# A change to a kernel

A Trainium2 kernel in raw Bass. Each change is traced through the code before it is run; then its result is given, and at the end why.

## The inputs

From the reference program:

~~~python
kernel_name = 'mk_gnn_preln_d4_gnn_r8_35d8ca'
~~~

The reference program's inputs, by name, type and shape:

~~~text
x: float32 [12500, 64]
src: int32 [212500]
dst: int32 [212500]
edge_attr_32: float32 [212500, 32]
L0_gnn_Wh: float32 [4, 64, 64]
L0_gnn_weight: float32 [256, 64]
L1_gnn_W: float32 [64, 128]
L1_gnn_b: float32 [64]
L2_gnn_W1: float32 [64, 128]
L2_gnn_as1: float32 [8, 16]
L2_gnn_ad1: float32 [8, 16]
L2_gnn_b1: float32 [128]
L2_gnn_W2: float32 [128, 128]
L2_gnn_as2: float32 [8, 16]
L2_gnn_ad2: float32 [8, 16]
L2_gnn_b2: float32 [128]
L2_gnn_W3: float32 [128, 64]
L2_gnn_as3: float32 [1, 64]
L2_gnn_ad3: float32 [1, 64]
L2_gnn_b3: float32 [64]
L2_gnn_Wp: float32 [64, 64]
L2_gnn_bp: float32 [64]
L3_gnn_u: float32 [64]
L3_gnn_W1a: float32 [96, 128]
L3_gnn_b1a: float32 [128]
L3_gnn_W1b: float32 [128, 128]
L3_gnn_b1b: float32 [128]
L3_gnn_W1c: float32 [128, 64]
L3_gnn_b1c: float32 [64]
L3_gnn_W2a: float32 [129, 128]
L3_gnn_b2a: float32 [128]
L3_gnn_W2b: float32 [128, 64]
L3_gnn_b2b: float32 [64]
~~~

## The kernel

This version passes the check below. Parts that the changes do not touch are left out, as marked.

~~~python
from contextlib import ExitStack
import numpy as np
import concourse.bass as bass
from concourse import mybir
F32 = mybir.dt.float32
BF16 = mybir.dt.bfloat16
I32 = mybir.dt.int32
ALU = mybir.AluOpType
ACT = mybir.ActivationFunctionType
AX = mybir.AxisListType
P = 128
N = 12500
# ... lines 13 to 15 left out
NT = -(-N // P)
NP = NT * P
GT = 16
GROUP = GT * P
NG = -(-E // (4 * GROUP)) * 4
IT = NG // 2
T = NG * GT
EP = T * P
TB = T // P
HEADS, CH = 8, 16
H0 = 4
BIG = 1.0e38
# ... lines 28 to 31 left out
QUADS = GT // QT
BANK = 512
CHUNK = NT // 7
CHUNKS = [slice(t, t + CHUNK) for t in range(0, NT, CHUNK)]
G4 = range(4)
B2 = range(2)
TURNS = NG // len(G4)
REAL = [min(GT, max(0, -(-E // P) - ((TURNS - 1) * len(G4) + k) * GT)) for k in G4]
assert T % P == 0 and QT * DE == P and NT % CHUNK == 0 and N < P * P
class Tally:
    def __init__(self, ph, name, per_turn=0, inc=1, ahead=0):
        self.sem, self.per_turn, self.inc, self.ahead = ph.sem(name), per_turn, inc, ahead
    def at(self, it, n):
        return it * (self.per_turn * self.inc) + (n * self.inc + self.ahead)
# ... lines 46 to 51 left out
class Phase:
# ... lines 53 to 57 left out
    def sb(self, name, shape, dt=F32):
        return self.stack.enter_context(self.nc.sbuf_tensor(f"{self.name}_{name}", shape, dt))
    def ps(self, name, shape, dt=F32):
        return self.stack.enter_context(self.nc.psum_tensor(f"{self.name}_{name}", shape, dt))
# ... lines 62 to 68 left out
    def run(self, sync=None, gpsimd=None, scalar=None, tensor=None, vector=None, keep=False, when=None):
# ... lines 70 to 88 left out
def scatter(e, table, index, rows, bound=None):
    kw = {} if bound is None else dict(bounds_check=bound, oob_is_err=False)
    return e.indirect_dma_start(table, bass.IndirectOffsetOnAxis(ap=index, axis=0), rows, None, **kw)
def over(ap, n):
    return ap.unsqueeze(len(ap.shape)).to_broadcast([*ap.shape, n])
# ... lines 94 to 106 left out
    buf, turn = k % len(G4), k // len(G4)
# ... lines 108 to 122 left out
def by_head(a, heads):
    return a.rearrange("p t (h c) -> p t h c", h=heads)
class Kernel:
    def __init__(self, nc, ins, out):
        self.nc, self.ins, self.out = nc, ins, out
        self.top = ExitStack()
    def sb(self, name, shape, dt=F32):
        return self.top.enter_context(self.nc.sbuf_tensor(name, shape, dt))
# ... lines 131 to 135 left out
        self.ident = self.sb("ident", [P, P])
# ... lines 137 to 153 left out
        ph = Phase(self.nc, "const")
        iota_i = ph.sb("iota_i", [P, P], I32)
        part_i = ph.sb("part_i", [P, 1], I32)
        filled, numbered = (ph.sem(k) for k in ("filled", "numbered"))
# ... lines 158 to 174 left out
        ph.run(gpsimd=gpsimd, vector=vector)
# ... lines 176 to 182 left out
        both = ph.ps("d_ps", [P, BANK])
        ps, off_ps = both[:, 0:P], both[:, P:P + 1]
        loaded = [Tally(ph, f"d_loaded{k}", 1, 16) for k in B2]
# ... lines 186 to 188 left out
        summed = Tally(ph, "d_summed", 2 * QUADS, ahead=2)
        set_up, opened, scanned, offsets, ve = (ph.sem(k) for k in ("d_set_up", "d_opened", "d_scanned", "d_offsets", "d_ve"))
# ... lines 191 to 240 left out
        ph = Phase(self.nc, "e0")
        U = len(G4) * QUADS
        source, out_v = by_group(self.pairs_d), by_group(out)
        ends_v = last.rearrange("a (g t) c -> g a t c", t=GT)
        rows = self.edge_rows
        key = [ph.sb(f"key{k}", [P, GT]) for k in G4]
        got = [ph.sb(f"got{k}", [P, GT, D]) for k in G4]
        equal = [ph.sb(f"equal{k}", [P, GT, P]) for k in B2]
        outs = [ph.sb(f"outs{k}", [P, GT, D]) for k in B2]
        ps_key = [ph.ps(f"ps_key{k}", [P, QT, P]) for k in B2]
        ps_sum = [ph.ps(f"ps_sum{k}", [P, QT, P]) for k in B2]
        loaded = [Tally(ph, f"loaded{k}", 1, 16) for k in G4]
        gathered = [Tally(ph, f"gathered{k}", 1, 16 * GT) for k in G4]
        stored = [Tally(ph, f"stored{k}", 2, 48, ahead=16) for k in B2]
        keyed = Tally(ph, "keyed", len(G4))
        spread = Tally(ph, "spread", U)
        equaled = Tally(ph, "equaled", U, ahead=2)
        summed = Tally(ph, "summed", U, ahead=U)
# ... lines 259 to 276 left out
        equal_b = [ph.sb(f"equal_b{k}", [P, GT, P], BF16) for k in B2]
# ... lines 278 to 301 left out
        ve, scanned, offsets, tables_made, tables_out, tables_in = (
            ph.sem(k) for k in ("ve", "scanned", "offsets", "tables_made", "tables_out", "tables_in"))
# ... lines 304 to 311 left out
        def at(q):
            return q // QUADS, slice((q % QUADS) * QT, (q % QUADS + 1) * QT)
# ... lines 314 to 521 left out
            def sums(it, q):
                k, tiles = at(q)
                e.wait_ge(gathered[k].sem, arrived(gathered, it, k))
                e.wait_ge(equaled.sem, equaled.at(it, q + 1))
                e.wait_ge(copied.sem, copied.at(it, q - 1))
                for i in range(QT):
                    t = tiles.start + i
                    last_i = e.matmul(ps_sum[q % 2][:, i, 0:D], equal[k % 2][:, t, :], got[k][:, t, :], start=True, stop=True)
                last_i.then_inc(summed.sem, 1)
# ... lines 531 to 551 left out
        ph.run(sync=sync, gpsimd=gpsimd, vector=vector, scalar=scalar, tensor=tensor)
    def sort(self):
        ph = Phase(self.nc, "sort0")
# ... lines 555 to 574 left out
        U = 2 * GT
        loaded = [Tally(ph, f"loaded{k}", 1, 48) for k in B2]
        ints = Tally(ph, "ints", 4)
        split = Tally(ph, "split", 2)
        filled = Tally(ph, "filled", 2, ahead=2)
# ... lines 580 to 731 left out
        ph.run(sync=sync, vector=vector, tensor=tensor, scalar=scalar, gpsimd=gpsimd, when=self.unsorted)
    def sort_rows(self):
        ph = Phase(self.nc, "sort1")
        n4 = len(G4)
        U = n4 * QUADS
# ... lines 737 to 742 left out
        value = [ph.sb(f"value{k}", [P, GT, 3 * D], BF16) for k in G4]
        rows = [ph.sb(f"rows{k}", [P, GT, 1 + D]) for k in G4]
# ... lines 745 to 748 left out
        before = ph.sb("before", [P, QT, P])
# ... lines 750 to 760 left out
        loaded = [Tally(ph, f"loaded{k}", 1, 16) for k in G4]
        brought = [Tally(ph, f"brought{k}", 1, 32) for k in G4]
# ... lines 763 to 781 left out
        spread = SpreadStarts(self, ph, 1, self.own_rows, self.values1, "own")
        def at(q):
            k, i = divmod(q, QUADS)
            return k, range(i * QT, (i + 1) * QT)
# ... lines 786 to 972 left out
        ph.run(sync=sync, vector=vector, tensor=tensor, scalar=scalar, gpsimd=gpsimd)
        self.own_kept.stack.close()
    def carried_pass(self, values, out, last):
        ph = Phase(self.nc, "e1")
# ... lines 977 to 980 left out
        n4 = len(G4)
        U = n4 * QUADS
        CUTS = 8
        rows_v, values_v, out_v = by_group(self.sorted_rows), by_group(values), by_group(out)
        ends_v = last.rearrange("a (g t) c -> g a t c", t=GT)
        rows = [ph.sb(f"rows{k}", [P, GT, 1 + D]) for k in G4]
        value = [ph.sb(f"value{k}", [P, GT, 3 * D], BF16) for k in G4]
        equal = [ph.sb(f"equal{k}", [P, QT, P], BF16) for k in range(U)]
        cut = [ph.sb(f"cut{k}", [P, 3, QT, D], BF16) for k in range(CUTS)]
        rest = [ph.sb(f"rest{k}", [P, QT, D]) for k in G4]
        outs = [ph.sb(f"outs{k}", [P, GT, D]) for k in G4]
# ... lines 992 to 994 left out
        loaded = [Tally(ph, f"loaded{k}", 1, 32) for k in G4]
        stored = [Tally(ph, f"stored{k}", 1, 48, ahead=48) for k in G4]
        spread = Tally(ph, "spread", U)
        equaled = Tally(ph, "equaled", U, ahead=n4)
        fills = Tally(ph, "fills", U, ahead=U)
        added = Tally(ph, "added", U, ahead=2)
# ... lines 1001 to 1006 left out
        summed = Tally(ph, "summed", U, ahead=U)
# ... lines 1008 to 1023 left out
        def sync(e):
# ... lines 1025 to 1042 left out
            with e.Fori(0, TURNS - 1) as it:
# ... lines 1044 to 1046 left out
            for k in G4:
                store(TURNS - 1, k)
            for k in G4:
                e.wait_ge(stored[k].sem, stored[k].at(0, TURNS))
        def tensor(e):
            def spread_keys(it, q):
                k, tiles, turn = place(q)
                if q % QUADS == 0:
                    e.wait_ge(loaded[k].sem, loaded[k].at(it, 1 + turn))
                e.wait_ge(equaled.sem, equaled.at(it, q + 1 - n4))
                for i in range(QT):
                    last_i = e.transpose(ps_key[q % 4][:, i, :], rows[k][:, tiles.start + i, 0:1].to_broadcast([P, P]), self.ident[:, :])
                last_i.then_inc(spread.sem, 1)
            def spread_rows(it, q):
                k, tiles, _ = place(q)
                e.wait_ge(equaled.sem, equaled.at(it, q + 1))
                e.wait_ge(added.sem, added.at(it, q - 1))
                for i in range(QT):
                    for a in range(3):
                        last_i = e.matmul(ps_fill[q % 2][:, i, 0:D], equal[q % U][:, i, :], value[k][:, tiles.start + i, a * D:(a + 1) * D],
                                          start=a == 0, stop=a == 2)
                last_i.then_inc(fills.sem, 1)
            def sums(it, q):
                e.wait_ge(cut_3.sem, cut_3.at(it, q + 1))
                e.wait_ge(copied.sem, copied.at(it, q - 1))
                for i in range(QT):
                    for a in range(3):
                        last_i = e.matmul(ps_sum[q % 2][:, i, 0:D], equal[q % U][:, i, :], cut[q % CUTS][:, a, i, :],
                                          start=a == 0, stop=a == 2)
                last_i.then_inc(summed.sem, 1)
            e.sem_inc(fills.sem, fills.ahead)
            e.sem_inc(summed.sem, summed.ahead)
            stepped(e, (8, spread_keys), (6, spread_rows), (0, sums))
        def vector(e):
            def compare(it, q):
                k, tiles, _ = place(q)
                e.wait_ge(spread.sem, spread.at(it, q + 1))
                e.wait_ge(summed.sem, summed.at(it, q + 1 - U))
                e.tensor_tensor(equal[q % U][:, :, :], ps_key[q % 4][:, :, :], over(rows[k][:, tiles, 0], P), ALU.is_equal).then_inc(equaled.sem, 1)
            def add(it, q):
                k, tiles, _ = place(q)
                e.wait_ge(fills.sem, fills.at(it, q + 1))
                e.tensor_tensor(rows[k][:, tiles, 1:], ps_fill[q % 2][:, :, 0:D], rows[k][:, tiles, 1:], ALU.add).then_inc(added.sem, 1)
            def even_rests(it, q):
                if q % 2 == 0:
# ... lines 1092 to 1094 left out
                    e.scalar_tensor_tensor(rest[q % 4][:, :, :], rows[k][:, tiles, 1:], 0.0, cut[q % CUTS][:, 0],
                                           ALU.max, ALU.subtract).then_inc(less_even.sem, 1)
# ... lines 1097 to 1099 left out
            e.sem_inc(added.sem, added.ahead)
# ... lines 1101 to 1103 left out
        def scalar(e):
            def first_part(it, q):
                k, tiles, _ = place(q)
                e.wait_ge(added.sem, added.at(it, q + 1))
                e.wait_ge(summed.sem, summed.at(it, q + 1 - CUTS))
                if q % 2:
                    e.wait_ge(cut_3.sem, cut_3.at(it, q + 1 - n4))
                    e.activation(rest[q % 4][:, :, :], rows[k][:, tiles, 1:], ACT.Relu).then_inc(relued.sem, 1)
                e.activation(cut[q % CUTS][:, 0], rows[k][:, tiles, 1:], ACT.Relu).then_inc(cut_1.sem, 1)
            def second_part(it, q):
                less = less_odd if q % 2 else less_even
                e.wait_ge(less.sem, less.at(it, q // 2 + 1))
                e.activation(cut[q % CUTS][:, 1], rest[q % 4][:, :, :], ACT.Copy).then_inc(cut_2.sem, 1)
            def copy_sums(it, q):
                k, tiles, _ = place(q)
                e.wait_ge(summed.sem, summed.at(it, q + 1))
                e.wait_ge(stored[k].sem, stored[k].at(it, 0))
                e.activation(outs[k][:, tiles, :], ps_sum[q % 2][:, :, 0:D], ACT.Copy).then_inc(copied.sem, 1)
# ... lines 1122 to 1126 left out
        def gpsimd(e):
            def odd_rests(it, q):
                if q % 2:
                    e.wait_ge(relued.sem, relued.at(it, q // 2 + 1))
                    e.wait_ge(cut_1.sem, cut_1.at(it, q + 1))
                    e.tensor_tensor(rest[q % 4][:, :, :], rest[q % 4][:, :, :], cut[q % CUTS][:, 0], ALU.subtract).then_inc(less_odd.sem, 1)
            def third_part(it, q):
                e.wait_ge(cut_2.sem, cut_2.at(it, q + 1))
                e.tensor_tensor(cut[q % CUTS][:, 2], rest[q % 4][:, :, :], cut[q % CUTS][:, 1], ALU.subtract).then_inc(cut_3.sem, 1)
            e.wait_ge(group_known, 1)
            tiles_in.gpsimd(e)
            e.sem_inc(cut_3.sem, cut_3.ahead)
            stepped(e, (3, odd_rests), (1, third_part))
        ph.run(sync=sync, tensor=tensor, vector=vector, scalar=scalar, gpsimd=gpsimd)
    def gat_pass(self, name, table, out, last, values, heads, ch):
        ph = Phase(self.nc, name)
        U = len(G4) * QUADS
        HF = heads * ch
        FG, FO = HF + heads, HF + 2 * heads
        source = by_group(self.pairs_d)
# ... lines 1147 to 1153 stand in the diff
        outs = [ph.sb(f"outs{k}", [P, GT, FO]) for k in B2]
        PW = 256 if FG > P else P
        ps_sum = [ph.ps(f"ps_sum{k}", [P, QT, PW]) for k in B2]
        loaded = [Tally(ph, f"loaded{k}", 1, 16) for k in G4]
# ... lines 1158 to 1164 stand in the diff
        turns = ph.sem("turns")
        value = [ph.sb(f"value{k}", [P, GT, HEADS]) for k in G4]
        values_v = by_group(values)
        W = GT * heads
# ... lines 1169 to 1196 stand in the diff
        def buf(k):
            return k % len(G4)
        def at(q):
            return q // QUADS, slice((q % QUADS) * QT, (q % QUADS + 1) * QT)
        def quad(k, i):
            return k * QUADS + i
        def by_tile(a):
            return a.rearrange("p (t h) -> p t h", h=heads)
        def sync(e):
            def bring_value(g, k):
                e.dma_start(value[k][:, :, :], values_v[g, :, :, :].rearrange("g p t c -> (g p) t c")).then_inc(loaded[k].sem, 16)
            def bring_equal(g, k):
                e.dma_start(equal_b[k][:, :, :], equal_v[g, :, :, :].rearrange("g p t c -> (g p) t c")).then_inc(brought[k].sem, 16)
            for k in G4:
                e.sem_inc(rows_in[k].sem, 16)
            for k in G4:
                bring_value(bass.ds(k, 1), k)
                bring_equal(bass.ds(k, 1), k)
# ... lines 1215 to 1228 stand in the diff
        def gpsimd(e):
            def group(it, k, tiles):
                e.wait_ge(rows_in[k].sem, rows_in[k].at(it, 1))
                for t in range(tiles):
                    if t % QT == 0:
                        e.wait_ge(summed.sem, summed.at(it, (k + 1) * QUADS - U + t // QT))
                        e.sem_inc(turns, 1)
                    gather(e, got[k][:, t, :], table[:, :], rows[k][:, t, 1:2]).then_inc(gathered[k].sem, 16)
            with e.Fori(0, TURNS - 1) as it:
                for k in G4:
# ... lines 1239 to 1252 stand in the diff
                t = tiles.start + i
                last_i = e.matmul(ps_sum[q % 2][:, i, 0:FG], equal[q % 4][:, i, :], got[k][:, t, :], start=True, stop=True)
            last_i.then_inc(summed.sem, 1)
        def act_copy(e, it, q):
            k, tiles = at(q)
            e.wait_ge(summed.sem, summed.at(it, q + 1))
            e.wait_ge(stored[k % 2].sem, stored[k % 2].at(it, k // 2))
            e.activation(outs[k % 2][:, tiles, 0:FG], ps_sum[q % 2][:, :, 0:FG], ACT.Copy).then_inc(copied.sem, 1)
            if q % QUADS == QUADS - 1:
                e.wait_ge(copied.sem, copied.at(it, q + 1))
                e.wait_ge(m_kept.sem, m_kept.at(it, k + 1))
                g = bass.ds(it * len(G4) + k, 1)
                e.dma_start(out_v[g, :, :, :].rearrange("g p t c -> (g p) t c"), outs[k % 2][:, :, :]).then_inc(stored[k % 2].sem, 16)
                for a in B2:
                    e.dma_start(ends_v[g, a, :, :], outs[k % 2][a * (P - 1):a * (P - 1) + 1, :, :]).then_inc(stored[k % 2].sem, 16)
        def pe_stage(e, it, new, mid, old):
# ... lines 1269 to 1348 stand in the diff
            e.wait_ge(summed.sem, summed.at(it, q - 3))
            e.activation(equal[q % 4][:, :, :], equal_b[buf(k)][:, tiles, :], ACT.Copy).then_inc(equaled.sem, 1)
        def act_stage(e, it, new, mid, old):
            def copy_and_equal(i):
                if old is not None:
# ... lines 1354 to 1373 stand in the diff
            with e.Fori(0, TURNS - 1) as it:
                for k in G4:
                    stage(e, it, k + 2, k + 1, k)
            for k in G4:
                left = [g if g < n4 else None for g in (k + 2, k + 1, k)]
                stage(e, TURNS - 1, *left)
# ... lines 1380 to 1394 stand in the diff
                e.sem_inc(stored[k].sem, stored[k].ahead)
# ... lines 1396 to 1401 stand in the diff
        ph.run(sync=sync, gpsimd=gpsimd, tensor=tensor, vector=vector, scalar=scalar)
    def attr_pass(self, name, table, out, last, weights, own_weights):
        ph = Phase(self.nc, name)
        n4, H = len(G4), 2 * D
        U = n4 * QUADS
        source, out_v, attrs_v, equal_v = (by_group(a) for a in (self.pairs_d, out, self.attr_d, self.equal_d))
        ends_v = last.rearrange("a (g t) c -> g a t c", t=GT)
        w_attr, bias_a, w_mid, b_rows, one_rows = weights
        w_own, w_right, w_left, w_c_t, w_join, bias_e = own_weights
# ... lines 1411 to 1415 left out
        rows = self.edge_rows
        got = [ph.sb(f"got{k}", [P, GT, H]) for k in G4]
        attrs = [ph.sb(f"attrs{k}", [P, GT, DE]) for k in G4]
        equal_b = [ph.sb(f"equal_b{k}", [P, GT, P], BF16) for k in G4]
        equal = [ph.sb(f"equal{k}", [P, GT, P]) for k in B2]
        outs = [ph.sb(f"outs{k}", [P, GT, H]) for k in B2]
# ... lines 1422 to 1425 left out
        loaded = [Tally(ph, f"loaded{k}", 1, 16) for k in G4]
        brought = [Tally(ph, f"brought{k}", 1, 32) for k in G4]
# ... lines 1428 to 1434 left out
        message = Tally(ph, "message", U, ahead=2)
        equaled = Tally(ph, "equaled", U, ahead=U)
        summed = Tally(ph, "summed", U, ahead=U)
        copied = Tally(ph, "copied", U, ahead=2)
        turns = ph.sem("turns")
        def at(q):
            k, i = divmod(q, QUADS)
            return k, slice(i * QT, (i + 1) * QT)
        def sync(e):
            def bring_attrs(g, k):
                e.dma_start(attrs[k][:, :, :], attrs_v[g, :, :, :].rearrange("g p t c -> (g p) t c")).then_inc(brought[k].sem, 16)
            def bring_equal(g, k):
                e.dma_start(equal_b[k][:, :, :], equal_v[g, :, :, :].rearrange("g p t c -> (g p) t c")).then_inc(brought[k].sem, 16)
            for k in G4:
                e.sem_inc(loaded[k].sem, 16)
# ... lines 1450 to 1453 left out
            with e.Fori(0, TURNS - 1) as it:
                for k in G4:
                    g = bass.ds(it * n4 + (n4 + k), 1)
                    e.wait_ge(gathered[k].sem, gathered[k].at(it, 1))
                    e.dma_start(rows[k][:, :, :], source[g, :, :, :].rearrange("g p t c -> (g p) t c")).then_inc(loaded[k].sem, 16)
# ... lines 1459 to 1462 left out
        def gpsimd(e):
            def group(it, k, tiles):
                e.wait_ge(loaded[k].sem, loaded[k].at(it, 1))
                for t in range(tiles):
                    if t % QT == 0:
                        e.wait_ge(summed.sem, summed.at(it, (k + 1) * QUADS - U + t // QT))
                        e.sem_inc(turns, 1)
                    gather(e, got[k][:, t, :], table[:, :], rows[k][:, t, 1:2]).then_inc(gathered[k].sem, 16)
            with e.Fori(0, TURNS - 1) as it:
                for k in G4:
                    group(it, k, GT)
            for k in G4:
                group(TURNS - 1, k, REAL[k])
        def pe_own_turn(e, b):
# ... lines 1477 to 1479 left out
            for t in range(ts.start, ts.stop):
                last_i = e.transpose(ps_first[b % 2][0:K2, t - ts.start, :], self.feat[:, t, 0:K2], self.ident[:, :])
            last_i.then_inc(own_up, 1)
        def pe_own(e, b):
# ... lines 1484 to 1487 left out
            for i in range(ts.stop - ts.start):
                last_i = e.matmul(ps_second[b % 2][:, i, :], h_t[b % 4][0:K2, i, :], w_own[:, :], start=True, stop=True)
            last_i.then_inc(own_made, 1)
        def act_own(e, b):
# ... lines 1492 to 1495 left out
            e.activation(h_t[b % 4][0:K2, 0:n, :], ps_first[b % 2][0:K2, 0:n, :], ACT.Copy).then_inc(own_down, 1)
# ... lines 1497 to 1500 left out
        def pe_attr(e, it, q):
            k, tiles = at(q)
            e.wait_ge(brought[k % n4].sem, brought[k % n4].at(it, 1 + k // n4))
            e.wait_ge(attr_down.sem, attr_down.at(it, q - 1))
            e.transpose(ps_at[q % 2][:, 0:P], attrs[k % n4][:, tiles, :].rearrange("p t f -> p (t f)"), self.ident[:, :]).then_inc(attr_up.sem, 1)
        def pe_first(e, it, q):
# ... lines 1507 to 1510 left out
            for i in range(QT):
                e.transpose(ps_first[q % 2][:, i, :], got[k % n4][:, tiles.start + i, :], self.ident[:, :])
                last_i = e.matmul(ps_first[q % 2][:, i, :], w_attr[:, i, :], attr_t[q % 4][:, :], start=False, stop=True,
                                  skip_group_check=True)
            last_i.then_inc(first.sem, 1)
        def pe_second(e, it, q):
# ... lines 1517 to 1519 left out
            for i in range(QT):
                last_i = e.matmul(ps_second[q % 2][:, i, :], h_t[q % 4][:, i, :], w_mid[:, :], start=False, stop=True,
                                  skip_group_check=True)
            last_i.then_inc(second.sem, 1)
        def pe_sum(e, it, q):
# ... lines 1525 to 1528 left out
            for i in range(QT):
                t = tiles.start + i
                last_i = e.matmul(ps_sum[q % 2][:, i, :], equal[k % 2][:, t, :], got[k % n4][:, t, :], start=True, stop=True)
# ... lines 1532 to 1616 left out
        ph.run(sync=sync, gpsimd=gpsimd, tensor=tensor, vector=vector, scalar=scalar)
    def finish_sums(self, name, s, out, last, FO, heads=0):
        HF = FO - 2 * heads
        ph = Phase(self.nc, name)
        rows = ph.sb("rows", [P, TB, FO])
        patch = ph.sb("patch", [P, TB, FO])
        acc_t = ph.sb("acc_t", [P, T])
        run = ph.sb("run", [P, T + 1])
        ps = [ph.ps(f"ps{k}", [P, QT, P]) for k in range(8)]
        link = self.links[:, s, :]
        loaded, patch_in, turned, kept, ve, scanned, patched, patch_out = (
            ph.sem(k) for k in ("loaded", "patch_in", "turned", "kept", "ve", "scanned", "patched", "patch_out"))
        quads = [(b0, min(QT, TB - b0)) for b0 in range(0, TB, QT)]
        NQ = len(quads)
        if heads:
            H = slice(0, heads)
            ch = HF // heads
# ... lines 1634 to 1638 left out
            picked, maxed, less, exped, summed, m_up, m_in, s_up, s_in, wide, used = (ph.sem(k) for k in (
                "picked", "maxed", "less", "exped", "summed", "m_up", "m_in", "s_up", "s_in", "wide", "used"))
            flat = [p[:, :, :].rearrange("p a b -> p (a b)") for p in ps]
            small = [flat[k][:, 0:TB * heads].rearrange("p (b h) -> p b h", h=heads) for k in (4, 5)]
# ... lines 1643 to 1646 left out
        F = HF if heads else FO
# ... lines 1648 to 1663 left out
        def tensor(e):
            e.wait_ge(loaded, 16)
            n = 0
            for to, cols, f in ins:
                for b0, m in quads:
                    if n >= NQ:
                        e.wait_ge(kept, n - NQ + 1)
                    for i in range(m):
                        last_i = e.transpose(ps[n % NQ][0:f, i, :], rows[:, b0 + i, cols], self.ident[:, :])
                    last_i.then_inc(turned, 1)
                    n += 1
            if heads:
                e.wait_ge(maxed, 1)
                for b in range(TB):
                    last_i = e.transpose(small[0][:, b, :], m_run[:, b * P:(b + 1) * P], self.ident[H, H])
# ... lines 1679 to 1682 left out
                for j, (t0, w) in enumerate(spans):
                    if j >= 2:
                        e.wait_ge(used, 2 * (j - 1))
                    for a, of in enumerate((scale, decay)):
                        last_i = e.matmul(flat[j % 2 * 2 + a][0:HF, 0:w], pick[:, :], of[:, t0:t0 + w], start=True, stop=True)
                    last_i.then_inc(wide, 1)
                e.wait_ge(summed, 1)
                for b in range(TB):
                    last_i = e.transpose(small[1][:, b, :], s_run[:, b * P:(b + 1) * P], self.ident[H, H])
# ... lines 1692 to 1764 left out
        ph.run(sync=sync, gpsimd=gpsimd if heads else None, tensor=tensor, vector=vector, scalar=scalar)
# ... lines 1766 to 1768 left out
        score = self.feat[:, :, D:D + H0]
# ... lines 1770 to 1777 left out
        ph = Phase(self.nc, "b0a")
# ... lines 1779 to 1788 left out
        wh_in, line_in, pairs_copied, ve, found, agreed, turned, kept, made, read, folded, scored = (
            ph.sem(k) for k in ("wh_in", "line_in", "pairs_copied", "ve", "found", "agreed", "turned", "kept", "made", "read",
                                "folded", "scored"))
# ... lines 1792 to 1904 left out
        ph.run(sync=sync, gpsimd=gpsimd, tensor=tensor, vector=vector, scalar=scalar)
        ph = Phase(self.nc, "b0b")
        top, top_all, total, total_all = (ph.sb(k, [P, H0]) for k in ("top", "top_all", "total", "total_all"))
# ... lines 1908 to 1913 left out
        wo_in, real, topped, top_done, less, exped, totaled, total_done, ve, weighed, made_b, read_b, halved, summed, y_out = (
            ph.sem(k) for k in ("wo_in", "real", "topped", "top_done", "less", "exped", "totaled", "total_done", "ve",
                                "weighed", "made", "read", "halved", "summed", "y_out"))
# ... lines 1917 to 1976 left out
        ph.run(sync=sync, gpsimd=gpsimd, tensor=tensor, vector=vector, scalar=scalar)
# ... lines 1978 to 1989 left out
        ph = Phase(self.nc, "b0c")
        agg, ex = ph.sb("agg", [P, NT, D]), ph.sb("ex", [P, CHUNK, D])
        w = ph.sb("w", [D, 2, D])
        bias = ph.sb("bias", [P, D])
        own = self.feat[:, :, D:2 * D]
        other = ph.sb("other", [P, NT, 3, D], BF16)
        rest, rest_own = (ph.sb(k, [P, 2, QT, D]) for k in ("rest", "rest_own"))
# ... lines 1997 to 1999 left out
        w_in, tables_out, added = ph.sem("w_in"), ph.sem("tables_out"), ph.sem("added")
# ... lines 2001 to 2072 left out
        ph.run(sync=sync, gpsimd=gpsimd, tensor=tensor, vector=vector, scalar=scalar)
# ... lines 2074 to 2081 left out
        ph = Phase(self.nc, "b1c")
        agg = self.feat[:, :, 0:D]
        own = self.feat[:, :, D:2 * D]
# ... lines 2085 to 2124 left out
        ph.run(sync=sync, gpsimd=gpsimd, tensor=tensor, vector=vector, scalar=scalar)
        self.gat_tables = opened.table, opened.own
    def gat_layer(self, n, heads, ch, table, own):
        HF = heads * ch
        FG, FO = HF + heads, HF + 2 * heads
# ... lines 2130 to 2133 left out
    def gat_next(self, n, heads, ch, tables, out, next_heads, next_ch, after=None):
        ins = self.ins
        HF = heads * ch
        FG = next_heads * next_ch + next_heads
        ph = Phase(self.nc, f"g{n}c")
# ... lines 2139 to 2178 left out
        ph.run(sync=sync, gpsimd=gpsimd, tensor=tensor, vector=vector, scalar=scalar)
        return opened.table, opened.own
    def block23(self):
        ins = self.ins
        H = 2 * D
        tables = self.gat_tables
        for n, heads, ch, after in ((1, HEADS, CH, None), (2, 1, D, ins["L2_gnn_Wp"])):
            out_g = self.gat_layer(n, HEADS, CH, *tables)
            tables = self.gat_next(n, HEADS, CH, tables, out_g, heads, ch, after)
        rows_g, own = tables
# ... lines 2189 to 2202 left out
        ph = Phase(self.nc, "g3c")
# ... lines 2204 to 2212 left out
        cut = ph.sb("cut", [3, 3, H], BF16)
# ... lines 2214 to 2321 left out
        ph.run(sync=sync, gpsimd=close.collect.gpsimd, tensor=tensor, vector=vector, scalar=scalar)
# ... lines 2323 to 2325 left out
        ph = Phase(self.nc, "b3c")
# ... lines 2327 to 2558 left out
class Merge:
# ... lines 2560 to 2565 left out
    def vector(self, e, to, acc, s, m, rows_in=None):
        heads, ch, ve, c = self.heads, self.ch, self.ve, self.c
        HF = heads * ch
# ... lines 2569 to 2595 left out
class GatClose:
    def __init__(self, kn, ph, heads, ch, table, own, out, bias_row, ring=2):
        self.kn, self.heads, self.ch, self.HF, self.table, self.own, self.ring = kn, heads, ch, heads * ch, table, own, ring
        HF, FG, FO = self.HF, self.HF + heads, self.HF + 2 * heads
# ... lines 2600 to 2711 left out
class GatOpen:
    def __init__(self, kn, ph, n, heads, ch, K, hid, ready, ring=None, after=None):
        self.ins, self.n, self.heads, self.HF, self.K, self.hid, self.ring, self.after = kn.ins, n, heads, heads * ch, K, hid, ring, after
        HF, FG = self.HF, self.HF + heads
# ... lines 2716 to 2833 left out
~~~

## The check

Each version is built for the chip and then run in the instruction-level simulator with its race detector on. The run must end, and the outputs must be finite and agree with the reference within bounds. A version can fail by a data race, a semaphore race, a deadlock, NaN or inf, wrong values, a read of memory that it has not written, or a refusal by the build. The simulator fills memory that was never written with NaN and refuses most reads of bytes that still belong to an earlier tile.

## Change 1, to the kernel above

~~~diff
--- before.py
+++ after.py
@@ -1147,7 +1147,6 @@
         out_v = by_group(out)
         ends_v = last.rearrange("a (g t) c -> g a t c", t=GT)
         rows = self.edge_rows
-        key = [ph.sb(f"key{k}", [P, GT]) for k in G4]
         got = [ph.sb(f"got{k}", [P, GT, FG]) for k in G4]
         equal = [ph.sb(f"equal{k}", [P, QT, P]) for k in G4]
         equal_b = [ph.sb(f"equal_b{k}", [P, GT, P], BF16) for k in G4]
@@ -1158,7 +1157,6 @@
         rows_in = [Tally(ph, f"rows_in{k}", 1, 16) for k in G4]
         gathered = [Tally(ph, f"gathered{k}", 1, 16 * GT) for k in G4]
         stored = [Tally(ph, f"stored{k}", 2, 48, ahead=16) for k in B2]
-        keyed = Tally(ph, "keyed", len(G4))
         equaled = Tally(ph, "equaled", U, ahead=U)
         summed = Tally(ph, "summed", U, ahead=U)
         copied = Tally(ph, "copied", U, ahead=2)
@@ -1169,28 +1167,38 @@
         n4 = len(G4)
         key_rep = [ph.sb(f"key_rep{k}", [P, GT, heads]) for k in B2]
         key_t = [ph.sb(f"key_t{k}", [P, P]) for k in B2]
+        link = [ph.sb(f"link{k}", [P, P]) for k in B2]
         mask = [ph.sb(f"mask{k}", [P, P + 1]) for k in B2]
-        score = ph.sb("score", [P, GT, heads])
+        ends_score = [ph.sb(f"ends_score{k}", [P, P]) for k in B2]
+        own = ph.sb("own", [P, GT, heads])
+        total = ph.sb("total", [P, P])
+        score = ph.sb("score", [P, P])
         run = ph.sb("run", [P, P])
         top = ph.sb("top", [P, P])
-        diff = ph.sb("diff", [P, GT, heads])
-        small = [ph.ps(f"small{k}", [P, 4, P]) for k in B2]
+        less = ph.sb("less", [P, P])
+        ex = ph.sb("ex", [P, P])
+        up = [ph.ps(f"up{k}", [P, 3, P]) for k in B2]
+        down = [ph.ps(f"down{k}", [P, 2, P]) for k in B2]
         equal_v = by_group(self.equal_d)
         brought = [Tally(ph, f"brought{k}", 1, 16) for k in G4]
-        cut = [ph.sb(f"cut{k}", [P, 3, GT, heads], BF16) for k in B2]
-        rest = [ph.sb(f"rest{k}", [P, 2, GT, heads]) for k in B2]
-        cuts = Tally(ph, "cuts", 5 * n4, ahead=5 * n4)
         repeated = Tally(ph, "repeated", n4)
         key_up = Tally(ph, "key_up", n4, ahead=2)
-        key_down = Tally(ph, "key_down", n4)
-        filled = Tally(ph, "filled", n4, ahead=2)
-        masked = Tally(ph, "masked", 2 * n4)
-        scores = Tally(ph, "scores", 4 * n4)
-        score_up = Tally(ph, "score_up", n4)
+        value_up = Tally(ph, "value_up", n4)
+        key_down = Tally(ph, "key_down", n4, ahead=2)
+        linked = Tally(ph, "linked", n4)
+        masked = Tally(ph, "masked", n4, ahead=2)
+        spread = Tally(ph, "spread", n4, ahead=2)
+        picked = Tally(ph, "picked", n4)
+        score_up = Tally(ph, "score_up", n4, ahead=1)
+        added = Tally(ph, "added", n4, ahead=2)
+        leaked = Tally(ph, "leaked", n4)
+        scanned = Tally(ph, "scanned", n4)
         topped = Tally(ph, "topped", n4)
-        top_up = Tally(ph, "top_up", n4)
-        less = Tally(ph, "less", n4)
+        lessened = Tally(ph, "lessened", n4)
         exped = Tally(ph, "exped", n4)
+        top_down = Tally(ph, "top_down", n4)
+        ex_down = Tally(ph, "ex_down", n4, ahead=1)
+        weighed = Tally(ph, "weighed", n4, ahead=2)
         m_kept = Tally(ph, "m_kept", n4, ahead=2)
         message = Tally(ph, "message", n4, ahead=2)
         edges, again = ph.sem("edges"), ph.sem("again")
@@ -1215,14 +1223,15 @@
             with e.Fori(0, TURNS - 1) as it:
                 for k in G4:
                     g = bass.ds(it * len(G4) + (len(G4) + k), 1)
-                    e.wait_ge(cuts.sem, cuts.at(it, 5 * (k + 1)))
+                    e.wait_ge(value_up.sem, value_up.at(it, k + 1))
                     bring_value(g, k)
+                    e.wait_ge(repeated.sem, repeated.at(it, k + 1))
                     e.wait_ge(gathered[k].sem, gathered[k].at(it, 1))
                     e.dma_start(rows[k][:, :, :], source[g, :, :, :].rearrange("g p t c -> (g p) t c")).then_inc(rows_in[k].sem, 16)
                     e.wait_ge(equaled.sem, equaled.at(it, (k + 1) * QUADS))
                     bring_equal(g, k)
             for k in G4:
-                e.wait_ge(keyed.sem, keyed.at(TURNS - 1, k + 1))
+                e.wait_ge(repeated.sem, repeated.at(TURNS - 1, k + 1))
                 e.wait_ge(gathered[k].sem, arrived(gathered, TURNS - 1, k))
                 e.dma_start(rows[k][:, :, :], source[k, :, :, :]).then_inc(again, 16)
             e.wait_ge(again, 4 * 16)
@@ -1239,14 +1248,10 @@
                     group(it, k, GT)
             for k in G4:
                 group(TURNS - 1, k, REAL[k])
-        def dve_key(e, it, k):
-            e.wait_ge(rows_in[buf(k)].sem, rows_in[buf(k)].at(it, 1 + k // len(G4)))
-            e.wait_ge(loaded[buf(k)].sem, loaded[buf(k)].at(it, 1 + k // len(G4)))
-            e.wait_ge(summed.sem, summed.at(it, (k + 1) * QUADS - U))
-            e.tensor_copy(key[buf(k)][:, :], rows[buf(k)][:, :, 0]).then_inc(keyed.sem, 1)
         def pe_sum(e, it, q):
             k, tiles = at(q)
             e.wait_ge(message.sem, message.at(it, k + 1))
+            e.wait_ge(weighed.sem, weighed.at(it, k + 1))
             e.wait_ge(equaled.sem, equaled.at(it, q + 1))
             e.wait_ge(copied.sem, copied.at(it, q - 1))
             for i in range(QT):
@@ -1269,80 +1274,65 @@
             def sums(i):
                 if old is not None:
                     pe_sum(e, it, quad(old, i))
+            if new is not None:
+                u = up[new % 2]
+                e.wait_ge(repeated.sem, repeated.at(it, new + 1))
+                e.wait_ge(key_down.sem, key_down.at(it, new - 1))
+                e.transpose(u[0:W, 0, :], key_rep[new % 2][:, :, :].rearrange("p t h -> p (t h)"), self.ident[:, :]).then_inc(key_up.sem, 1)
+                e.wait_ge(loaded[buf(new)].sem, loaded[buf(new)].at(it, 1 + new // n4))
+                e.wait_ge(spread.sem, spread.at(it, new - 1))
+                e.transpose(u[0:W, 1, :], value[buf(new)][:, :, 0:heads], self.ident[:, :]).then_inc(value_up.sem, 1)
             sums(0)
             if mid is not None:
-                sm = small[mid % 2]
-                e.wait_ge(cuts.sem, cuts.at(it, 5 * mid + 5))
-                e.wait_ge(brought[buf(mid)].sem, brought[buf(mid)].at(it, 1 + mid // n4))
-                e.wait_ge(key_down.sem, key_down.at(it, mid + 1))
-                for t in range(GT):
-                    for a in range(3):
-                        last_i = e.matmul(sm[:, 1, t * heads:(t + 1) * heads], equal_b[buf(mid)][:, t, :],
-                                          cut[mid % 2][:, a, t, :], start=a == 0, stop=a == 2)
-                last_i.then_inc(filled.sem, 1)
-                e.wait_ge(scores.sem, scores.at(it, 4 * mid + 2))
-                e.transpose(sm[0:W, 2, :], score[:, :, :].rearrange("p t h -> p (t h)"), self.ident[:, :]).then_inc(score_up.sem, 1)
+                e.wait_ge(picked.sem, picked.at(it, mid + 1))
+                e.wait_ge(added.sem, added.at(it, mid - 1))
+                e.transpose(up[mid % 2][0:W, 2, :], own[:, :, :].rearrange("p t h -> p (t h)"), self.ident[:, :]).then_inc(score_up.sem, 1)
             sums(1)
+            sums(2)
             if mid is not None:
                 e.wait_ge(topped.sem, topped.at(it, mid + 1))
-                e.transpose(sm[:, 3, :], top[:, :], self.ident[:, :]).then_inc(top_up.sem, 1)
-            sums(2)
+                e.wait_ge(m_kept.sem, m_kept.at(it, mid - 1))
+                e.transpose(down[mid % 2][:, 1, 0:W], top[0:W, :], self.ident[0:W, 0:W]).then_inc(top_down.sem, 1)
+                e.wait_ge(exped.sem, exped.at(it, mid + 1))
+                e.wait_ge(message.sem, message.at(it, mid - 1))
+                e.wait_ge(weighed.sem, weighed.at(it, mid - 1))
+                e.transpose(down[mid % 2][:, 0, 0:W], ex[0:W, :], self.ident[0:W, 0:W]).then_inc(ex_down.sem, 1)
             sums(3)
+        def dve_stage(e, it, new, mid, old):
             if new is not None:
-                sm = small[new % 2]
-                e.wait_ge(repeated.sem, repeated.at(it, new + 1))
-                e.wait_ge(message.sem, message.at(it, new - 1))
-                e.wait_ge(m_kept.sem, m_kept.at(it, new - 1))
-                e.transpose(sm[0:W, 0, :], key_rep[new % 2][:, :, :].rearrange("p t h -> p (t h)"), self.ident[:, :]).then_inc(key_up.sem, 1)
-        def dve_stage(e, it, new, mid, old):
+                e.wait_ge(rows_in[buf(new)].sem, rows_in[buf(new)].at(it, 1 + new // n4))
+                e.wait_ge(key_up.sem, key_up.at(it, new - 1))
+                e.tensor_copy(key_rep[new % 2][:, :, :], over(rows[buf(new)][:, :, 0], heads)).then_inc(repeated.sem, 1)
             if mid is not None:
-                sm, m, rows_mid = small[mid % 2], mask[mid % 2], got[buf(mid)]
-            if new is not None:
-                dve_key(e, it, new)
-                e.wait_ge(keyed.sem, keyed.at(it, new + 1))
-                e.wait_ge(key_up.sem, key_up.at(it, new - 1))
-                e.tensor_copy(key_rep[new % 2][:, :, :], over(key[buf(new)][:, :], heads)).then_inc(repeated.sem, 1)
-                e.wait_ge(filled.sem, filled.at(it, new - 1))
-                v, c3, r = value[buf(new)][:, :, 0:heads], cut[new % 2], rest[new % 2]
-                e.tensor_copy(c3[:, 0], v).then_inc(cuts.sem, 1)
-                e.wait_ge(cuts.sem, cuts.at(it, 5 * new + 1))
-                e.tensor_tensor(r[:, 0], v, c3[:, 0], ALU.subtract).then_inc(cuts.sem, 1)
-                e.wait_ge(cuts.sem, cuts.at(it, 5 * new + 2))
-                e.tensor_copy(c3[:, 1], r[:, 0]).then_inc(cuts.sem, 1)
-                e.wait_ge(cuts.sem, cuts.at(it, 5 * new + 3))
-                e.tensor_tensor(r[:, 1], r[:, 0], c3[:, 1], ALU.subtract).then_inc(cuts.sem, 1)
-                e.wait_ge(cuts.sem, cuts.at(it, 5 * new + 4))
-                e.tensor_copy(c3[:, 2], r[:, 1]).then_inc(cuts.sem, 1)
-            if mid is not None:
-                e.wait_ge(filled.sem, filled.at(it, mid + 1))
+                u, m, rows_mid = up[mid % 2], mask[mid % 2], got[buf(mid)]
                 e.wait_ge(gathered[buf(mid)].sem, arrived(gathered, it, mid))
-                e.wait_ge(message.sem, message.at(it, mid))
-                e.tensor_tensor(diff[:, :, :], by_tile(sm[:, 1, 0:W]), rows_mid[:, :, HF:FG], ALU.add).then_inc(scores.sem, 1)
-                e.wait_ge(scores.sem, scores.at(it, 4 * mid + 1))
-                e.scalar_tensor_tensor(score[:, :, :], diff[:, :, :], 0.2, diff[:, :, :], ALU.mult, ALU.max).then_inc(scores.sem, 1)
-            if mid is not None:
+                e.wait_ge(score_up.sem, score_up.at(it, mid))
+                e.tensor_copy(own[:, :, :], rows_mid[:, :, HF:FG]).then_inc(picked.sem, 1)
                 e.wait_ge(score_up.sem, score_up.at(it, mid + 1))
-                e.wait_ge(masked.sem, masked.at(it, 2 * mid + 2))
-                e.tensor_tensor_scan(run[0:W, :], m[0:W, 0:P], sm[0:W, 2, :], 0.0, ALU.add, ALU.max).then_inc(scores.sem, 1)
-                e.wait_ge(scores.sem, scores.at(it, 4 * mid + 3))
+                e.wait_ge(spread.sem, spread.at(it, mid + 1))
+                e.tensor_tensor(total[0:W, :], u[0:W, 2, :], ends_score[mid % 2][0:W, :], ALU.add).then_inc(added.sem, 1)
+                e.wait_ge(added.sem, added.at(it, mid + 1))
+                e.scalar_tensor_tensor(score[0:W, :], total[0:W, :], 0.2, total[0:W, :], ALU.mult, ALU.max).then_inc(leaked.sem, 1)
+                e.wait_ge(leaked.sem, leaked.at(it, mid + 1))
+                e.wait_ge(masked.sem, masked.at(it, mid + 1))
+                e.tensor_tensor_scan(run[0:W, :], m[0:W, 0:P], score[0:W, :], 0.0, ALU.add, ALU.max).then_inc(scanned.sem, 1)
+                e.wait_ge(scanned.sem, scanned.at(it, mid + 1))
+                e.wait_ge(ex_down.sem, ex_down.at(it, mid))
                 e.tensor_tensor_scan(top[0:W, ::-1], m[0:W, P:0:-1], run[0:W, ::-1], 0.0, ALU.add, ALU.max).then_inc(topped.sem, 1)
-            if mid is not None:
-                e.wait_ge(top_up.sem, top_up.at(it, mid + 1))
-                e.tensor_tensor(diff[:, :, :], score[:, :, :], by_tile(sm[:, 3, 0:W]), ALU.subtract).then_inc(less.sem, 1)
-            if mid is not None:
-                e.wait_ge(exped.sem, exped.at(it, mid + 1))
-                e.wait_ge(m_kept.sem, m_kept.at(it, mid + 1))
-                weight = by_tile(sm[:, 1, 0:W])
-                e.tensor_copy(weight, rows_mid[:, :, HF:FG]).then_inc(scores.sem, 1)
-                e.wait_ge(scores.sem, scores.at(it, 4 * mid + 4))
-                hs = by_head(rows_mid[:, :, 0:HF], heads)
-                e.tensor_tensor(hs, hs, over(weight, ch), ALU.mult).then_inc(message.sem, 1)
+                e.wait_ge(topped.sem, topped.at(it, mid + 1))
+                e.tensor_tensor(less[0:W, :], score[0:W, :], top[0:W, :], ALU.subtract).then_inc(lessened.sem, 1)
             if new is not None:
                 e.wait_ge(key_down.sem, key_down.at(it, new + 1))
-                m, k_t = mask[new % 2], key_t[new % 2]
-                e.tensor_tensor(m[0:W, 1:P], k_t[0:W, 1:P], k_t[0:W, 0:P - 1], ALU.is_equal).then_inc(masked.sem, 1)
-                e.wait_ge(masked.sem, masked.at(it, 2 * new + 1))
-                e.tensor_scalar(m[0:W, 1:P], m[0:W, 1:P], -1.0, BIG, ALU.add, ALU.mult).then_inc(masked.sem, 1)
+                m, k_t, ln = mask[new % 2], key_t[new % 2], link[new % 2]
+                e.tensor_tensor(ln[0:W, 1:P], k_t[0:W, 1:P], k_t[0:W, 0:P - 1], ALU.is_equal).then_inc(linked.sem, 1)
+                e.wait_ge(linked.sem, linked.at(it, new + 1))
+                e.tensor_scalar(m[0:W, 1:P], ln[0:W, 1:P], -1.0, BIG, ALU.add, ALU.mult).then_inc(masked.sem, 1)
+                e.wait_ge(value_up.sem, value_up.at(it, new + 1))
+                e.tensor_tensor_scan(ends_score[new % 2][0:W, :], ln[0:W, :], up[new % 2][0:W, 1, :], 0.0, ALU.mult, ALU.add).then_inc(spread.sem, 1)
+            if mid is not None:
+                e.wait_ge(ex_down.sem, ex_down.at(it, mid + 1))
+                hs = by_head(rows_mid[:, :, 0:HF], heads)
+                e.tensor_tensor(hs, hs, over(by_tile(down[mid % 2][:, 0, 0:W]), ch), ALU.mult).then_inc(message.sem, 1)
         def act_equal(e, it, q):
             k, tiles = at(q)
             e.wait_ge(brought[buf(k)].sem, brought[buf(k)].at(it, 1 + k // n4))
@@ -1354,20 +1344,24 @@
                     act_copy(e, it, quad(old, i))
                 if (old if i < 2 else mid) is not None:
                     act_equal(e, it, quad(mid - 1 if old is None else old, i + 2))
+            if new is not None:
+                e.wait_ge(key_up.sem, key_up.at(it, new + 1))
+                e.wait_ge(masked.sem, masked.at(it, new - 1))
+                e.activation(key_t[new % 2][0:W, :], up[new % 2][0:W, 0, :], ACT.Copy).then_inc(key_down.sem, 1)
             copy_and_equal(0)
             copy_and_equal(1)
             if mid is not None:
-                sm = small[mid % 2]
-                e.wait_ge(less.sem, less.at(it, mid + 1))
-                e.activation(got[buf(mid)][:, :, HF:FG], diff[:, :, :], ACT.Exp).then_inc(exped.sem, 1)
+                d = down[mid % 2]
+                e.wait_ge(lessened.sem, lessened.at(it, mid + 1))
+                e.wait_ge(ex_down.sem, ex_down.at(it, mid))
+                e.activation(ex[0:W, :], less[0:W, :], ACT.Exp).then_inc(exped.sem, 1)
+                e.wait_ge(top_down.sem, top_down.at(it, mid + 1))
                 e.wait_ge(stored[mid % 2].sem, stored[mid % 2].at(it, mid // 2))
-                e.activation(outs[mid % 2][:, :, FG:FO], by_tile(sm[:, 3, 0:W]), ACT.Copy).then_inc(m_kept.sem, 1)
+                e.activation(outs[mid % 2][:, :, FG:FO], by_tile(d[:, 1, 0:W]), ACT.Copy).then_inc(m_kept.sem, 1)
+                e.wait_ge(ex_down.sem, ex_down.at(it, mid + 1))
+                e.activation(got[buf(mid)][:, :, HF:FG], by_tile(d[:, 0, 0:W]), ACT.Copy).then_inc(weighed.sem, 1)
             copy_and_equal(2)
             copy_and_equal(3)
-            if new is not None:
-                e.wait_ge(key_up.sem, key_up.at(it, new + 1))
-                e.wait_ge(message.sem, message.at(it, new - 1))
-                e.activation(key_t[new % 2][0:W, :], small[new % 2][0:W, 0, :], ACT.Copy).then_inc(key_down.sem, 1)
         def staged(e, stage):
             stage(e, 0, 0, None, None)
             stage(e, 0, 1, 0, None)
@@ -1380,15 +1374,16 @@
         def tensor(e):
             e.sem_inc(summed.sem, summed.ahead)
             e.sem_inc(key_up.sem, key_up.ahead)
-            e.sem_inc(filled.sem, filled.ahead)
+            e.sem_inc(ex_down.sem, ex_down.ahead)
+            e.sem_inc(score_up.sem, score_up.ahead)
             staged(e, pe_stage)
         def vector(e):
-            e.sem_inc(message.sem, message.ahead)
-            e.sem_inc(cuts.sem, cuts.ahead)
-            e.memset(mask[0][:, :], -BIG).then_inc(edges, 1)
-            e.memset(mask[1][:, :], -BIG).then_inc(edges, 1)
-            e.memset(top[:, :], 0.0).then_inc(edges, 1)
-            e.wait_ge(edges, 3)
+            for made in (message, masked, spread, added):
+                e.sem_inc(made.sem, made.ahead)
+            for k in B2:
+                e.memset(mask[k][:, :], -BIG).then_inc(edges, 1)
+                e.memset(link[k][:, 0:1], 0.0).then_inc(edges, 1)
+            e.wait_ge(edges, 4)
             staged(e, dve_stage)
         def scalar(e):
             for k in B2:
@@ -1396,6 +1391,8 @@
             e.sem_inc(copied.sem, copied.ahead)
             e.sem_inc(equaled.sem, equaled.ahead)
             e.sem_inc(m_kept.sem, m_kept.ahead)
+            e.sem_inc(key_down.sem, key_down.ahead)
+            e.sem_inc(weighed.sem, weighed.ahead)
             staged(e, act_stage)
             for k in B2:
                 e.wait_ge(stored[k].sem, stored[k].at(0, NG // 2))
~~~

### Trace

1. The hunks in order.
   - gat_pass setup drops `key` and `keyed`.
   - Scratch: `cut`, `rest`, `diff` and `small[2]` ([P,4,P], 2048 B) go. `link`, `ends_score`, `own`, `total`, `less`, `ex`, `up[2]` ([P,3,P], 1536 B) and `down[2]` ([P,2,P], 1024 B) come, with new Tallies.
   - sync: waits on `cuts`/`keyed` become waits on `value_up`/`repeated`.
   - gpsimd side: `dve_key` is removed; `pe_sum` gains a `weighed` wait.
   - `pe_stage`: the fill matmul goes. Key and value transposes go to up slices 0 and 1, own score to slice 2, top and ex to down slices 1 and 0.
   - `dve_stage`: links, masks, a spreading scan and scores in the transposed layout, and the message.
   - `act_stage`: key_t copy moves to the front; exp writes `ex`; `m_kept` and `weighed` copy out of `down`.
   - Preambles: new `sem_inc` aheads, memsets of mask and link, edges wait 4.

2. Space. The four sums per stage give QUADS=4, QT=4. With heads=8, ch=16: HF=128, FG=136, FO=144, W=128, PW=256. Each `ps_sum` is 4*256*4=4096 B, so two take four banks. `up` and `down` at one bank each take four more, eight in all, which fits. If packed without padding the total is 13312 B, which also fits.

3. Aheads. `key_up` 2, `ex_down` 1, `score_up` 1 come from tensor; `message`, `masked`, `spread`, `added` 2 each from vector through `made.ahead`; `key_down`, `weighed`, `m_kept` 2 from scalar. All match the declarations. Edges: two memsets for each k in B2 gives 4, matching `wait_ge(edges, 4)`.

4. First reads. Is column 0 of `link` written before the spreading scan? `e.memset(link[k][:, 0:1], 0.0)` covers it, and `ln[0:W, 1:P]` covers the rest. mask columns 0 and P come from the -BIG memset. `top`, `ex`, `less`, `total` are used only over 0:W, which is what their writers cover, and the transposes of `top`/`ex` take `self.ident[0:W, 0:W]`. No unwritten byte appears.

5. Values. The scan `state = link*state + value` starts each run of equal keys afresh, replacing a matmul with the equality matrix. It agrees if each run's value lies at its first row in the tile; `SpreadStarts` points there, though the writing lines are left out. Leaky ReLU after the transpose commutes with it, and the two max scans keep their mask slices. Each Vector instruction has at most one PSUM tensor: `u[0:W,2,:]` with ends_score, ln with `up[..,1,:]`, hs with `down`. Legal by the Trainium skill's PSUM page.

6. Deadlock? First trip, stage(0,-,-): DVE repeats (key_up.at(0,-1)=1, met by 2). PE transposes the key (key_down.at(0,-1)=1 met) and then value. ACT copies key_t. DVE links, masks, spreads. Stage(1,0,-): picked(0) needs score_up 1, met by the ahead. PE score_up(0) needs picked 1. DVE runs to lessened(0). PE top_down, ACT exp (ex_down 1 met), PE ex_down, ACT weighed, DVE message. In a middle trip, sums(2) of old needs copy 0 and equal 2, both made in `copy_and_equal(0)`, before the exp. The last stages only drop new, then mid. No cycle.

7. Reuse of SBUF. `less` is rewritten after `ex_down.at(it, mid)`, whose transpose followed exp of mid-1. `own` is rewritten after score_up of mid-1. key_t is rewritten after masked of new-2. rows are refilled after `repeated` and gathers; value after `value_up`. `weighed` writes got HF:FG while the message touches 0:HF, disjoint, and pe_sum waits for both. These orderings hold.

8. Banks of `up`. PE issues `e.transpose(u[0:W, 0, :], ...).then_inc(key_up.sem, 1)`, then waits for loaded and `spread.at(it, new - 1)`, then transposes into `u[0:W, 1, :]`. ACT waits `key_up.at(it, new + 1)` and reads `up[new % 2][0:W, 0, :]`. Does anything keep the second transpose off until that read ends? For new=0: key_up reaches 3, ACT may start; PE needs loaded[0] at 16 and spread at 1, already 2. Neither comes from ACT's read. For new=2, spread must be 3, that is spread(0), again older. `key_down.at(it, new - 1)` concerns new-2. ACT has no `value_up` wait either. Slices 0 and 1 are bytes 0-511 and 512-1023 of one tensor; bank-aligned they are in one bank, partitions 0:W in the same quadrants. A TensorE write and a ScalarE read are thus unordered. The Trainium skill's PSUM page says two engines on one bank and quadrant collide even at disjoint columns, with no arbitration. The removed code had `key_down.at(it, mid + 1)` before its PE write to slice 1; that wait is gone.

   Packing closes only part: up1 unpadded would begin at 8192+1536=9728 and its slice 1 at 10240 in the next bank, but up0 still holds slices 0 and 1 at 8192-9215, one bank.

9. Banks of `down`. After exped, PE writes `down[mid % 2][:, 0, 0:W]` while ACT, past top_down, reads `d[:, 1, 0:W]` for `m_kept`. PE waits only exped of mid, message and weighed of mid-2; `m_kept.at(it, mid - 1)` is older too. Unordered again in one bank. After `ex_down`, ACT reads slice 0 (weighed) and DVE reads slice 0 (message), both released by the same increment: two readers on one bank, which the same page also counts as a collision.

10. Other places in `up`. DVE's spread reading slice 1 waits key_down of new+1, so ACT is done. PE's slice 2 write waits picked of mid, issued after spread(mid) on DVE's strict FIFO, and added reads it after score_up. These are ordered.

11. Forecast. Arithmetic, semaphore counts and progress appear sound. The faults found are unordered accesses to one PSUM bank: first key_t's read of up slice 0 against the value transpose into slice 1, met in the first stage whenever the value group has arrived, then the two found in `down`, recurring each group. A detector of bank conflicts should stop there. The remaining doubt is whether it compares banks or only bytes.

Verdict before the run: it fails with a data race (chance of passing: 24 in 100).

### Result

The version failed with a data race.

~~~text
PsumBankConflict: PSUM bank conflict (core 0): PE WRITE(eg1_up0) and the earlier Activation READ(eg1_up0) both use PSUM bank 4, partitions 0-31, and nothing orders them: the earlier instruction is Activation instruction #8486 and engine PE is only synchronized with Activation instructions through #8485.
Prior Instruction I-16910 : ACT Activation wait:S[eg1_masked]>=1 out=[dt.float32@eg1_key_t0_set:[[128, 128], [1, 128]]] in=[dt.float32@eg1_up0_set:[[384, 128], [1, 128]], 0, 1, 0] func=ActivationFunctionType.Copy  update:S[eg1_key_down]++1
Current Instruction I-17366 :  PE Matmult wait:S[eg1_spread]>=1 out=[dt.float32@eg1_up0_set+128:[[384, 128], [1, 128]]] in=[dt.float32@ident_set:[[128, 128], [1, 128]], dt.float32@eg1_value0_set:[[128, 128], [1, 128]]] start_tensor_calc=True stop_tensor_calc=True is_transpose=True tile_size=(128, 128) tile_position=(0, 0)  update:S[eg1_value_up]++1
~~~

## Trying a fix

Step 8: eg1_key_down's slice-0 read, Activation #8486, is unordered with eg1_value_up's slice-1 write; PE knows only #8485. Wait for that copy before the value transpose. Step 9 needs waits on `m_kept` and `weighed`; step 8's packing concern needs full-bank `up` and `down`.

~~~diff
--- before.py
+++ after.py
@@ -1178,6 +1178,6 @@
         less = ph.sb("less", [P, P])
         ex = ph.sb("ex", [P, P])
-        up = [ph.ps(f"up{k}", [P, 3, P]) for k in B2]
-        down = [ph.ps(f"down{k}", [P, 2, P]) for k in B2]
+        up = [ph.ps(f"up{k}", [P, 4, P]) for k in B2]
+        down = [ph.ps(f"down{k}", [P, 4, P]) for k in B2]
         equal_v = by_group(self.equal_d)
         brought = [Tally(ph, f"brought{k}", 1, 16) for k in G4]
@@ -1282,4 +1282,5 @@
                 e.wait_ge(loaded[buf(new)].sem, loaded[buf(new)].at(it, 1 + new // n4))
                 e.wait_ge(spread.sem, spread.at(it, new - 1))
+                e.wait_ge(key_down.sem, key_down.at(it, new + 1))
                 e.transpose(u[0:W, 1, :], value[buf(new)][:, :, 0:heads], self.ident[:, :]).then_inc(value_up.sem, 1)
             sums(0)
@@ -1295,4 +1296,5 @@
                 e.transpose(down[mid % 2][:, 1, 0:W], top[0:W, :], self.ident[0:W, 0:W]).then_inc(top_down.sem, 1)
                 e.wait_ge(exped.sem, exped.at(it, mid + 1))
+                e.wait_ge(m_kept.sem, m_kept.at(it, mid + 1))
                 e.wait_ge(message.sem, message.at(it, mid - 1))
                 e.wait_ge(weighed.sem, weighed.at(it, mid - 1))
@@ -1332,4 +1334,5 @@
             if mid is not None:
                 e.wait_ge(ex_down.sem, ex_down.at(it, mid + 1))
+                e.wait_ge(weighed.sem, weighed.at(it, mid + 1))
                 hs = by_head(rows_mid[:, :, 0:HF], heads)
                 e.tensor_tensor(hs, hs, over(by_tile(down[mid % 2][:, 0, 0:W]), ch), ALU.mult).then_inc(message.sem, 1)
~~~

The three waits order every same-bank pair found. ACT copies `key_t` without the new value, makes `m_kept` before needing `ex_down`, and makes `weighed` without the new message, so no cycle appears. Full-bank tensors keep neighbours apart; with 8 heads PSUM totals 4 + 2 + 2 = 8 banks, exactly full. Residual risk is a value error in the spreading scan, whose input layout rests on left-out lines, or an overlooked ordering that this fault hid. Chance of passing: 84 in 100.

The patched version passed the check.

The run confirms that the patched version passes the check; it was not run on a chip. The patch cures the fault by real waits and keeps the new layout. It gives up overlap between each pair it orders. For the last pair, ACT could instead wait `message.at(it, mid + 1)` before `weighed`; no run tested that. "needs full-bank" is not shown: step 8 left the packing open, and no run tested that hunk or the `m_kept` and `weighed` waits alone.

## Why change 1 failed

The deciding rule comes from the Trainium skill's PSUM page: two engines on one bank and quadrant at once collide even at different columns, and two reads count as well.

In the passing kernel PE wrote slice 0 of `small` at the end of a stage and slice 1 in the next one, behind a wait on `key_down` for the same group. A chip would be harmed when the two accesses overlap: by the same page, error 1004 and wrong data in the reader.

The trace in hindsight. The forecast was right, and by the real cause, found in step 8.
False: step 1's "gpsimd side: `dve_key` is removed; `pe_sum` gains"; `dve_key` ran in `dve_stage` on Vector, `pe_sum` runs on PE.
The result settles step 11's doubt: the detector compares banks, not only bytes. Step 9's two conflicts in `down` never showed in a run, since the first failure stopped before them and the patched version orders both. Step 5 guesses where starts lie, its lines being left out; the patched version keeps that scan and its values passed. Step 2's padding stays open, since the patched version fills whole banks.

To carry over. When a change puts several small PSUM results into slices of one tile, check that any two accesses by different engines to one bank and quadrant are ordered, whichever slices they touch and even if both only read. An increment placed on the first of two writes releases a reader before the second.
